# A change to a kernel

A Trainium2 kernel in raw Bass. Each change is traced through the code before it is run; then its result is given, and at the end why.

## The inputs

From the reference program:

~~~python
kernel_name = 'mk_recurrent_d1_jaxref_r8_1667d9'
~~~

The reference program's inputs, by name, type and shape:

~~~text
L0_attn_hidden_states: float32 [2, 1024, 256]
L0_attn_in_proj_w: float32 [1344, 256]
L0_attn_conv_w: float32 [768, 4]
L0_attn_conv_b: float32 [768]
L0_attn_dt_bias: float32 [64]
L0_attn_A_log: float32 [64]
L0_attn_D: float32 [64]
L0_attn_norm_w: float32 [512]
L0_attn_out_proj_w: float32 [256, 512]
L0_ffn_router_w: float32 [256, 8]
L0_ffn_gate_w: float32 [8, 256, 512]
L0_ffn_up_w: float32 [8, 256, 512]
L0_ffn_down_w: float32 [8, 512, 256]
~~~

## The kernel

This version passes the check below. Parts that the changes do not touch are left out, as marked.

~~~python
from contextlib import ExitStack
import concourse.bass as bass
import numpy as np
from concourse import mybir
FP32 = mybir.dt.float32
I32 = mybir.dt.int32
U32 = mybir.dt.uint32
ALU = mybir.AluOpType
ACT = mybir.ActivationFunctionType
AX = mybir.AxisListType
P = 128
BATCH, SEQ, DM = 2, 1024, 256
DIN, HEADS, HD, NST, KC = 512, 64, 8, 128, 4
EXPERTS, DFF = 8, 512
EPS = 1e-5
TOK = BATCH * SEQ
TILES = TOK // P
TB = SEQ // P
GT = 4
GROUPS = TILES // GT
GW = GT * P
QB = TB // GT
DK = DM // P
HB = DIN // P
XB = HB + 2
LEVELS = 7
SUF, PRE, NEXT = LEVELS - 1, LEVELS, LEVELS + 1
SLOTS = NEXT + 1
XSLOTS = SUF + 1
M_PRE, M_NEXT, M_SAME = LEVELS - 1, LEVELS, LEVELS + 1
MAPS = LEVELS + 2
KF = DFF // P
NT = TILES + EXPERTS - 1
WE = DK * DFF * 2 + KF * DM
RW = HEADS + EXPERTS
XW = DM + 2
FXN = 4
CB = 4
RING = 4
C_ID, C_SUM, C_ONE, C_TRI, C_SHIFT = 0, 1, SLOTS + 1, SLOTS + 2, SLOTS + 3
C_MASK = C_SHIFT + 1
N_CONST = C_MASK + LEVELS - 1
D_BASE = 16
V_BIAS, V_ALOG, V_D = 0, HEADS, 2 * HEADS
LOG1P_DEGREE = 9
def constant_matrices():
    k, t = np.arange(P)[:, None], np.arange(P)[None, :]
    mats = [k == t]
    for lev in range(1, LEVELS):
        same = (k >> lev) == (t >> lev)
        mats.append(same & np.where((t >> lev) & 1, k <= t, k > t))
    mats += [k > t, k <= t, k == t + 1, k >= 0 * t, k < t, t == k + 1]
    for lev in range(1, LEVELS):
        mats.append(((k >> lev) & 1 == 0) & ((t >> lev) & 1 == 1) & ((k >> lev + 1) == (t >> lev + 1)))
    return np.stack([m.astype(np.float32) for m in mats], axis=1)
def log1p_coefficients():
    cheb = np.polynomial.chebyshev.Chebyshev.interpolate(
        lambda u: np.log1p(u) / u, LOG1P_DEGREE, domain=[0, 1])
    power = cheb.convert(kind=np.polynomial.Polynomial, domain=[-1, 1], window=[-1, 1])
    return [float(c) for c in power(np.polynomial.Polynomial([0.5, 1.0])).coef]
CHUNKS = {"conv": (1, 0), "pair": (3, 0), "head": (1, 1), "norm": (0, 0), "mid": (0, 5), "turn": (3, 0),
          "tail": (1, 0)}
def steps_of(last):
    cut = [0, 5, 9, 10, HB + XB]
    steps = []
    for u in range(TB):
        if u < GT or not last:
            steps += [("conv", u // GT + 1, i) for i in range(cut[u % GT], cut[u % GT + 1])]
        ahead = u + 1 < TB or not last
        if ahead:
            steps += [("pair", u + 1, 0)] * (u % 2) + [("head", u + 1, 0)]
        steps += [("norm", u - 1, 0)] * (u > 0) + [("mid", u, 0)]
        if ahead:
            steps.append(("turn", u + 1, 0))
        steps += [("tail", u - 1, 0)] * (u > 0)
    return steps + [("norm", TB - 1, 0), ("tail", TB - 1, 0)]
def numbered(steps, a, d):
    out = []
    for step in steps:
        out.append((*step, a, d))
        a, d = a + CHUNKS[step[0]][0], d + CHUNKS[step[0]][1]
    return out, a, d
def schedule():
    body, a_batch, d_batch = numbered(steps_of(False), 0, 0)
    last, a_last, d_last = numbered(steps_of(True), 0, 0)
    places = []
    for steps in (body, last):
        where = {(kind, u): (a, d) for kind, u, i, a, d in steps}
        for kind, u, i, a, d in body:
            if kind != "conv" and (u in (TB - 1, TB - 2) or u == TB):
                where[kind, u - TB] = (a - a_batch, d - d_batch)
        places.append(where)
    first = [("pair", 0, 0, *places[0]["pair", 0]), ("head", 0, 0, *places[0]["head", 0]),
             ("turn", 0, 0, *places[0]["turn", 0])]
    blocks = HB + XB
    a0, d0 = first[0][3] - blocks, first[1][4]
    first = [("conv", 0, i, a0 + i, d0) for i in range(blocks)] + first
    return first, body, last, places, (a_batch, d_batch), (a_last, d_last), (-a0, -d0)
def mixer_moe_kernel(nc, x_in, w_main, w_dr, conv_c, head_v, norm_c, w_out, w_gate, w_up, w_down,
                     consts, out):
    START, BODY, LAST, PLACES, (A_BATCH, D_BATCH), (A_LAST, D_LAST), (A_AHEAD, D_AHEAD) = schedule()
    assert A_BATCH % RING == 0 and D_BATCH % RING == 0
    A_P1 = 4 * GROUPS
    A_OFF, D_OFF = A_P1 + A_AHEAD, D_BASE + D_AHEAD
    A_END = A_OFF + (BATCH - 1) * A_BATCH + A_LAST
    D_END = D_OFF + (BATCH - 1) * D_BATCH + D_LAST
    A_SKIP = -PLACES[0]["turn", 0][0] - CHUNKS["turn"][0]
    D_SKIP = D_AHEAD - CHUNKS["head"][1]
    COEF = log1p_coefficients()
    x_dram = x_in.rearrange("(t p) d -> p t d", p=P)
    out_dram = out.rearrange("(t p) d -> p t d", p=P)
    xs_dram = nc.dram_tensor("x_by_expert", [NT * P, XW], FP32).ap()
    g_dram = nc.dram_tensor("gate_rows", [TOK + 1, DM], FP32).ap()
    o_dram = nc.dram_tensor("mixer_rows", [TOK, DM], FP32).ap()
# ... lines 115 to 117 left out
    with ExitStack() as ctx:
        def sb(name, cols, dt=FP32):
            return ctx.enter_context(nc.sbuf_tensor(name, [P, cols], dt))
        def sem(name):
            return ctx.enter_context(nc.semaphore(name))
        CONST = sb("CONST", N_CONST * P)[:, :].rearrange("p (m t) -> p m t", m=N_CONST)
        W_MAIN = sb("W_MAIN", DK * 2 * (DIN + P))[:, :].rearrange("p (k n) -> p k n", k=DK)
        W_DR = sb("W_DR", DK * RW)[:, :].rearrange("p (k n) -> p k n", k=DK)
        CONVC = sb("CONVC", XB * 5)[:, :].rearrange("p (b j) -> p b j", j=5)
        HEADV = sb("HEADV", 3 * HEADS)
        NORMC = sb("NORMC", HB)
        W_OUT = sb("W_OUT", HB * DM)[:, :].rearrange("p (b n) -> p b n", b=HB)
        DT = sb("DT", TILES * HEADS)
        DA = sb("DA", TILES * HEADS)
        PROB = sb("PROB", TILES)
        POS = sb("POS", TILES, U32)
        EXPERT_OF = sb("EXPERT_OF", NT + 1, I32)
        VARS = sb("VARS", TILES)
        RNORM = sb("RNORM", TILES)
        MHALF = sb("MHALF", TILES)
        EA = sb("EA", HEADS)
        ZERO = sb("ZERO", XW)[:, :]
        ARENA_COLS = 41740
        ARENA = sb("ARENA", ARENA_COLS)
        EARLY = 4
        WEXP_FLAT = ARENA[:, FXN * XW:FXN * XW + EXPERTS * WE]
        WEXP = WEXP_FLAT.rearrange("p (e c) -> p e c", e=EXPERTS)
        place = [0]
        def part(cols):
            at = place[0]
            place[0] += cols
            assert place[0] <= ARENA_COLS, place[0]
            return ARENA[:, at:at + cols]
        XNT = part(DK * TOK).rearrange("p (k t) -> p k t", k=DK)
        RAW = [part(KC - 1 + GW) for _ in range(CB)]
        HIST = part(XB * (KC - 1)).rearrange("p (b j) -> p b j", b=XB)
        ACC = [part(GW) for _ in range(CB)]
        TH = [raw[:, 0:GW] for raw in RAW]
        XBC, GATE = [], []
        for _ in range(QB):
            XBC.append(part(XB * GW).rearrange("p (b t) -> p b t", b=XB))
            GATE.append(part(HB * GW).rearrange("p (b t) -> p b t", b=HB))
            if len(GATE) == 1:
                assert place[0] >= FXN * XW + EARLY * WE
        conv_end = place[0]
        XS = [part(XSLOTS * DIN).rearrange("p (l c) -> p l c", l=XSLOTS) for _ in range(2)]
        E = [part(SLOTS * P).rearrange("p (l r h) -> p l r h", l=SLOTS, r=2) for _ in range(2)]
        ETOT = [part(HEADS) for _ in range(4)]
        E2 = [part(XSLOTS * HEADS).rearrange("p (l h) -> p l h", l=XSLOTS) for _ in range(2)]
        GM = [part((LEVELS - 1) * P).rearrange("p (l t) -> p l t", l=LEVELS - 1) for _ in range(2)]
        GD = part(2)
        GJUNK = part(2 * P)
        W0 = [part(P) for _ in range(2)]
        W1 = [part(P) for _ in range(2)]
        ET = [part(MAPS * P).rearrange("p (l t) -> p l t", l=MAPS) for _ in range(2)]
        Y = [part(DIN).rearrange("p (b t) -> p b t", b=HB) for _ in range(2)]
        PR = [part(DIN if i == LEVELS % 3 else DIN // 2) for i in range(3)]
        HG = [part(DIN).rearrange("p (b t) -> p b t", b=HB) for _ in range(2)]
        SQS = [part(P) for _ in range(2)]
        SQ = [part(DIN).rearrange("p (b t) -> p b t", b=HB) for _ in range(2)]
        S = part(DIN)
        S1 = part(DIN)
        BT = [part(P) for _ in range(2)]
        XT = [part(DIN) for _ in range(2)]
        O = [part(DM) for _ in range(2)]
        place[0] = conv_end
        X = part(TILES * XW).rearrange("p (t d) -> p t d", d=XW)
        XN = X
        XNS = [part(GT * DM).rearrange("p (c d) -> p c d", c=GT) for _ in range(2)]
        XTS = [part(GT * DM).rearrange("p (c k t) -> p c k t", c=GT, k=DK) for _ in range(2)]
        STATS = part(TILES * 6).rearrange("p (t s) -> p t s", t=TILES)
        MV = part(TILES * 2).rearrange("p (t s) -> p t s", t=TILES)
        VE = part(TILES)
        RS = part(TILES)
        DTR = part(TILES * RW)
        SP_V = part(TILES * HEADS)
        SP_U = part(TILES * HEADS)
        SP_W = part(TILES * HEADS)
        SP_P = part(TILES * HEADS)
        TE = TILES * EXPERTS
        SIG, R1, R2, HOT, RANK, TOTS = (part(TE) for _ in range(6))
        CUM = [part(TE), part(TE)]
        IOTA, IOTAF = part(EXPERTS), part(EXPERTS)
        IOTAT, IOTATF = part(NT * EXPERTS), part(NT * EXPERTS)
        FIRST = part(TILES)
        CNTI, CNTS = part(EXPERTS).bitcast(I32), part(EXPERTS).bitcast(I32)
        CNTF, BASE128 = part(EXPERTS), part(EXPERTS)
        ENDS = [part(EXPERTS), part(EXPERTS)]
        LE = part(NT * EXPERTS)
        EXF = part(NT)
        POSF = part(TILES)
        IOTAK = part(TILES)
        place[0] = 0
        FX = [part(XW) for _ in range(FXN)]
        place[0] = FXN * XW + EXPERTS * WE
        FXT = [part(DM).rearrange("p (k t) -> p k t", k=DK) for _ in range(2)]
        FT = [part(DFF) for _ in range(2)]
        FG = [part(DFF) for _ in range(2)]
        FH = [part(DFF) for _ in range(2)]
        FHT = [part(DFF).rearrange("p (k t) -> p k t", k=KF) for _ in range(2)]
        TZ = [part(DM) for _ in range(2)]
        FY = [part(DM) for _ in range(2)]
        TOKENS = part(NT).bitcast(U32)
        IDX_SEEN = part(1)
        IDX = [part(1).bitcast(U32) for _ in range(2)]
        ZX = part(TILES * DM)
        ZO = part(TILES * DM)
        place[0] = 0
        ZF = part(TILES * DM)
        BA = [ctx.enter_context(nc.psum_tensor(f"BA{i}", [P, 512], FP32)) for i in range(RING)]
        BD = [ctx.enter_context(nc.psum_tensor(f"BD{i}", [P, 512], FP32)) for i in range(RING)]
        def sems(names):
            return [sem(n) for n in names.split()]
# ... lines 231 to 238 left out
        v_ready, rank_written, routed, scattered, w_out_scaled, taps_halved = sems(
            "v_ready rank_written routed scattered w_out_scaled taps_halved")
        conv_done, taps_done, tanh_done = sems("conv_done taps_done tanh_done")
        e2_ready, x_scaled, s1_ready, y0_ready = sems("e2_ready x_scaled s1_ready y0_ready")
        w0_ready, hg_ready, sq_made, sq_ready, p_chain, y_chain = sems(
# ... lines 244 to 257 left out
        block = ctx.enter_context(nc.Block())
        def ident():
            return CONST[:, C_ID, :]
        def odd(ap, lev):
            m = 1 << lev
            if len(ap.shape) == 2:
                return ap.rearrange("p (q o m) -> p q o m", o=2, m=m)[:, :, 1, :]
            return ap.rearrange("p b (q o m) -> p b q o m", o=2, m=m)[:, :, :, 1, :]
        BX, BG, BU, BH = ([BA[0], BD[0]], [BA[1], BD[1]], [BA[2], BD[2]], [BA[3], BD[3]])
        BLOCKS = HB + XB
        Z_CHUNKS = (LEVELS - 1) // 2
        OFF, NEW = Z_CHUNKS, Z_CHUNKS + 1
        def a_no(b, i):
            return b * A_BATCH + (A_OFF + i)
        def d_no(b, i):
            return b * D_BATCH + (D_OFF + i)
        def bank_of_a(i):
            return BA[(A_OFF + i) % RING]
        def bank_of_d(i):
            return BD[(D_OFF + i) % RING]
        def skipped(u, count):
            return count if u == 0 else 0
        def run_first(step):
            for s in START[:CB - 1]:
                step(0, PLACES[0], *s)
        def run(engine, step, between=lambda n: None):
            for n, s in enumerate(START[CB - 1:]):
                step(0, PLACES[0], *s)
                between(n)
            with engine.Fori(0, BATCH - 1) as b:
                for s in BODY:
                    step(b, PLACES[0], *s)
            for s in LAST:
                step(BATCH - 1, PLACES[1], *s)
        def cols_of(u):
            return slice((u % GT) * P, (u % GT + 1) * P)
        def heads_of(ap, b, u):
            return ap[:, bass.ds(b * (TB * HEADS) + u * HEADS, HEADS)]
        def load_expert(e):
            signal = expert_loaded[e]
            nc.sync.dma_start(WEXP[:, e, 0:DK * DFF].rearrange("p (k n) -> p k n", k=DK),
                            w_gate[e].rearrange("(k p) n -> p k n", p=P)).then_inc(signal, 16)
            nc.sync.dma_start(WEXP[:, e, DK * DFF:2 * DK * DFF].rearrange("p (k n) -> p k n", k=DK),
                            w_up[e].rearrange("(k p) n -> p k n", p=P)).then_inc(signal, 16)
            nc.sync.dma_start(WEXP[:, e, 2 * DK * DFF:].rearrange("p (k n) -> p k n", k=KF),
                            w_down[e].rearrange("(k p) n -> p k n", p=P)).then_inc(signal, 16)
        @block.sync
        def _(sp):
# ... lines 306 to 322 left out
            def store_mixer(b, where, u):
                sp.wait_ge(a_moved, a_no(b, where["tail", u][0]) + (RING + 1))
                sp.dma_start(o_tiles[:, bass.ds(b * TB + u, 1), :], O[u % 2].unsqueeze(1)).then_inc(o_stored[u % 2], 16)
            with sp.Fori(0, BATCH - 1) as b:
                for u in range(TB):
                    store_mixer(b, PLACES[0], u)
            for u in range(TB):
                store_mixer(BATCH - 1, PLACES[1], u)
                if u == GT:
                    sp.wait_ge(hg_ready, 2 + (BATCH - 1) * TB + GT)
                    sp.wait_ge(scattered, 16 * TILES)
                    for k in range(FXN):
# ... lines 335 to 339 left out
            for e in range(EARLY, EXPERTS):
                load_expert(e)
            def load_x(k, slot):
                sp.wait_ge(fh_ready, k - (FXN - 1))
                sp.dma_start(FX[slot].unsqueeze(1), xs_tiles[:, bass.ds(k, 1), :]).then_inc(fx_loaded[slot], 16)
            with sp.Fori(1, NT // FXN) as i:
                for slot in range(FXN):
# ... lines 347 to 359 left out
        def _(pool):
# ... lines 361 to 384 left out
            pool.wait_ge(da_ready, 1)
            def pool_step(b, where, kind, u, _, a0, d0):
                if kind == "mid":
                    par, q, tile = u % 2, u // GT, b * TB + u
# ... lines 389 to 396 left out
                    for slot in range(XSLOTS):
                        chunk = slot // 2 if slot < SUF else NEW
                        pool.wait_ge(d_moved, d_no(b, where["mid", u - 2][1] + chunk) + (RING + 1))
                        nc.gpsimd.tensor_tensor(
                            out=XS[par][:, slot, :].rearrange("p (a h) -> p a h", a=HD),
# ... lines 402 to 405 left out
                    nc.gpsimd.tensor_tensor(
                        out=Y[par], in0=XBC[q % QB][:, 0:HB, cols_of(u)],
                        in1=ET[par][:, M_SAME, :].unsqueeze(1).to_broadcast([P, HB, P]),
                        op=ALU.mult).then_inc(y0_ready, 1)
                    pool.wait_ge(d_moved, d_no(b, where["mid", u - 1][1] + NEW) + (RING + 1))
                    if u == 0:
                        zero = ZERO[:, 0:DM].unsqueeze(1).to_broadcast([P, DIN // DM, DM])
# ... lines 413 to 429 left out
            def scatter_y(k, par):
                pool.wait_ge(token_kept, k + 1)
                nc.gpsimd.tensor_tensor(out=IDX[par], in0=TOKENS[:, bass.ds(k, 1)], in1=ZERO[:, 0:1].bitcast(U32),
                                        op=ALU.add).then_inc(idx_made, 1)
                pool.wait_ge(fy_ready, k + 5)
                if not (isinstance(k, int) and k == 0):
                    pool.wait_ge(fy_stored, k * 16)
                pool.wait_ge(idx_made, k + 1)
                nc.gpsimd.tensor_tensor(out=IDX_SEEN, in0=ZERO[:, 0:1], in1=ZERO[:, 0:1], op=ALU.add)
                pool.indirect_dma_start(
                    out=g_dram, out_offset=bass.IndirectOffsetOnAxis(ap=IDX[par], axis=0),
                    in_=FY[par], in_offset=None).then_inc(fy_stored, 16)
            HALF = NT // 4 * 2
# ... lines 443 to 465 left out
        def _(act):
# ... lines 467 to 482 left out
                        nc.scalar.activation(DTR[:, bass.ds(g * (GT * RW) + 2 * h * RW, 2 * RW)],
                                             BA[2 + h][:, 0:2 * RW], ACT.Copy).then_inc(a_moved, 1)
            act.wait_ge(consts_in, 16 * 5)
            nc.scalar.activation(EA[:, :], HEADV[:, V_ALOG:V_ALOG + HEADS], ACT.Exp).then_inc(ea_ready, 1)
            act.wait_ge(a_moved, RING + A_P1)
            nc.scalar.activation(SIG.rearrange("p (t e) -> p t e", e=EXPERTS),
                                 DTR.rearrange("p (t c) -> p t c", c=RW)[:, :, HEADS:], ACT.Exp,
                                 scale=-1.0).then_inc(sig_ready, 1)
            def conv_block(b, q, i, a0):
                par, blk = (q * BLOCKS + i) % CB, i - HB
                bank = bank_of_a(a0)
                act.wait_ge(a_written, a_no(b, a0) + 1)
                act.wait_ge(conv_done, b * (QB * BLOCKS) + (q * BLOCKS + i + 1))
                if i < HB:
                    nc.scalar.activation(TH[par], bank[:, :], ACT.Tanh, scale=0.5)
                    nc.scalar.activation(ACC[par], bank[:, :], ACT.Copy).then_inc(a_moved, 1)
                    return
                before = HIST[:, blk, :] if q % QB else ZERO[:, 0:KC - 1]
                nc.scalar.activation(RAW[par][:, 0:KC - 1], before, ACT.Copy)
                nc.scalar.activation(RAW[par][:, KC - 1:], bank[:, :], ACT.Copy)
                ins = nc.scalar.activation(ACC[par], bank[:, :], ACT.Identity, scale=CONVC[:, blk, KC - 1:KC],
                                           bias=CONVC[:, blk, KC:KC + 1])
                if q % QB == 0:
                    ins = nc.scalar.activation(HIST[:, blk, :], bank[:, GW - (KC - 1):GW], ACT.Copy)
                ins.then_inc(a_moved, 1)
            def conv_tanh(b, q, i):
                act.wait_ge(taps_done, b * (QB * XB) + (q * XB + i - HB + 1))
                nc.scalar.activation(TH[(q * BLOCKS + i) % CB], ACC[(q * BLOCKS + i) % CB], ACT.Tanh).then_inc(tanh_done, 1)
            def act_step(b, where, kind, u, i, a0, d0):
                par, tile = u % 2, b * TB + u
                if kind == "conv":
                    conv_block(b, u, i, a0)
                    if i > HB:
                        conv_tanh(b, u, i - 1)
                    if i == BLOCKS - 1:
                        conv_tanh(b, u, i)
                if kind == "pair":
                    act.wait_ge(e2_ready, tile + 2)
                    for j in range(2):
                        act.wait_ge(a_written, a_no(b, a0 + j) + 1)
                        sums = bank_of_a(a0 + j)[:, :].rearrange("p (l c h) -> p l c h", c=2, h=HEADS)
                        for c in range(2):
                            ins = nc.scalar.activation(
                                E[c][:, 4 * j:4 * j + 4, :, :],
                                sums[:, :, c, :].unsqueeze(2).to_broadcast([P, 4, 2, HEADS]), ACT.Exp)
                        ins.then_inc(a_moved, 1)
                    act.wait_ge(a_written, a_no(b, a0 + 2) + 1)
                    bank = bank_of_a(a0 + 2)
                    for c in range(2):
                        nc.scalar.activation(
                            E[c][:, NEXT, :, :],
                            bank[:, c * HEADS:(c + 1) * HEADS].unsqueeze(1).to_broadcast([P, 2, HEADS]), ACT.Exp)
                        ins = nc.scalar.activation(ETOT[u % 4 + c], bank[:, (2 + c) * HEADS:(3 + c) * HEADS], ACT.Exp)
                    ins.then_inc(a_moved, 1)
                if kind == "head":
                    act.wait_ge(s1_ready, tile + 1)
                    act.wait_ge(a_written, a_no(b, a0) + 1)
                    nc.scalar.activation(XT[par], bank_of_a(a0)[:, :], ACT.Copy).then_inc(a_moved, 1)
                if kind == "turn":
                    act.wait_ge(hg_ready, tile + 1)
                    for j in range(2):
                        act.wait_ge(a_written, a_no(b, a0 + j) + 1)
                        nc.scalar.activation(ET[par][:, 4 * j:4 * j + 4, :],
                                             bank_of_a(a0 + j)[:, :].rearrange("p (l t) -> p l t", l=4),
                                             ACT.Copy).then_inc(a_moved, 1)
                    act.wait_ge(a_written, a_no(b, a0 + 2) + 1)
                    bank = bank_of_a(a0 + 2)
                    nc.scalar.activation(BT[par], bank[:, 0:P], ACT.Copy)
                    nc.scalar.activation(ET[par][:, M_SAME, :], bank[:, P:2 * P], ACT.Copy).then_inc(
                        a_moved, 1 + skipped(u, A_SKIP))
                if kind == "norm":
                    act.wait_ge(hg_ready, tile + 3)
                    act.wait_ge(sq_ready, tile + 1)
                    nc.scalar.activation(SQ[par], HG[par], ACT.Square).then_inc(sq_made, 1)
                if kind == "tail":
                    act.wait_ge(a_written, a_no(b, a0) + 1)
                    act.wait_ge(o_stored[par], b * (8 * TB) + (16 * (u // 2) + 16))
                    nc.scalar.activation(VARS[:, bass.ds(tile, 1)], bank_of_a(a0)[:, DM:DM + 1], ACT.Copy)
                    nc.scalar.activation(O[par], bank_of_a(a0)[:, 0:DM], ACT.Copy).then_inc(a_moved, 1)
            act.wait_ge(taps_halved, 1)
            act.wait_ge(zero_made, 1)
# ... lines 564 to 567 left out
            nc.scalar.activation(SP_U, SP_U, ACT.Exp, scale=-1.0).then_inc(u_ready, 1)
            for blk in range(HB):
                ins = nc.scalar.activation(W_OUT[:, blk, :], W_OUT[:, blk, :], ACT.Copy, scale=NORMC[:, blk:blk + 1])
            ins.then_inc(w_out_scaled, 1)
            run(act, act_step)
            def gate(k, par):
                act.wait_ge(fg_full, k + 1)
                nc.scalar.activation(FT[par], BG[par][:, :], ACT.Tanh, scale=0.5)
                nc.scalar.activation(FG[par], BG[par][:, :], ACT.Copy).then_inc(ft_ready, 1)
            def turned(k, par):
                act.wait_ge(fxt_full, k + 1)
                nc.scalar.activation(FXT[par], BX[par][:, 0:DM].rearrange("p (k t) -> p k t", k=DK),
                                     ACT.Copy).then_inc(fxt_ready, 1)
            def hidden(k, par):
                act.wait_ge(fht_full, k + 1)
                nc.scalar.activation(FHT[par], BH[par][:, :].rearrange("p (k t) -> p k t", k=KF),
                                     ACT.Copy).then_inc(fht_ready, 1)
            def output(k, par):
                act.wait_ge(fy_full, k + 1)
                nc.scalar.activation(TZ[par], BX[par][:, DM:2 * DM], ACT.Tanh, scale=0.5).then_inc(tz_ready, 1)
            turned(0, 0)
            gate(0, 0)
# ... lines 590 to 607 left out
        def _(pe):
# ... lines 609 to 627 left out
            def pe_step(b, where, kind, u, i, a0, d0):
                par, tile, q = u % 2, b * TB + u, u // GT
                def bank_a(j):
                    pe.wait_ge(a_moved, a_no(b, a0 + j) + 1)
                    return bank_of_a(a0 + j)
                def bank_d(j):
                    pe.wait_ge(d_moved, d_no(b, d0 + j) + 1)
                    return bank_of_d(d0 + j)
                if kind == "conv":
                    bank = bank_a(0)
                    for k in range(DK):
# ... lines 639 to 641 left out
                    ins.then_inc(a_written, 1)
                if kind == "pair":
                    if u == 0:
                        pe.wait_ge(da_ready, 1)
                    da = DA[:, bass.ds(b * (TB * HEADS) + u * HEADS, 2 * HEADS)]
                    for j in range(2):
                        bank = bank_a(j)
                        for slot in range(4 * j, 4 * j + 4):
                            ins = nc.tensor.matmul(bank[:, (slot % 4) * 2 * HEADS:(slot % 4 + 1) * 2 * HEADS],
                                                   lhsT=CONST[:, C_SUM + slot, :], rhs=da, start=True, stop=True)
                        ins.then_inc(a_written, 1)
                    bank = bank_a(2)
                    for j, m in enumerate((C_SUM + NEXT, C_ONE)):
                        ins = nc.tensor.matmul(bank[:, j * 2 * HEADS:(j + 1) * 2 * HEADS], lhsT=CONST[:, m, :],
                                               rhs=da, start=True, stop=True)
                    ins.then_inc(a_written, 1)
                if kind == "head":
                    pe.wait_ge(conv_done, b * (QB * BLOCKS) + (CB + (q + 1) * BLOCKS))
                    bank = bank_d(0)
                    nc.tensor.matmul(bank[:, 0:P], lhsT=XBC[q % QB][:, HB, cols_of(u)],
                                     rhs=XBC[q % QB][:, HB + 1, cols_of(u)], start=True,
                                     stop=True).then_inc(d_written, 1 + skipped(u, D_SKIP))
                    bank = bank_a(0)
                    for blk in range(HB):
                        ins = nc.tensor.transpose(bank[:, blk * P:(blk + 1) * P], XBC[q % QB][:, blk, cols_of(u)], ident())
                    ins.then_inc(a_written, 1)
                if kind == "turn":
                    pe.wait_ge(a_moved, a_no(b, where["pair", u - par][0] + 2) + (RING + 1))
                    by_token = [E[par][:, slot, :, :].rearrange("p r h -> p (r h)")
                                for slot in [*range(LEVELS - 1), PRE]] + [W1[par]]
                    for j in range(2):
                        bank = bank_a(j)
# ... lines 674 to 678 left out
                    bank = bank_a(2)
                    nc.tensor.transpose(bank[:, 0:P], XBC[q % QB][:, HB, cols_of(u)], ident())
                    nc.tensor.transpose(bank[:, P:2 * P], W0[par], ident()).then_inc(
                        a_written, 1 + skipped(u, A_SKIP))
                if kind == "mid":
                    for lev in range(1, LEVELS):
                        if lev % 2 == 1:
                            bank = bank_d(lev // 2)
                        pe.wait_ge(x_scaled, tile * XSLOTS + lev)
                        for blk in range(HB):
                            at = ((lev - 1) % 2) * HB * 64 + blk * 64
                            ins = nc.tensor.matmul(bank[:, at:at + 64], lhsT=XS[par][:, lev - 1, blk * P:(blk + 1) * P],
                                                   rhs=odd(GM[par][:, lev - 1, :], lev), start=True, stop=True)
                        if lev % 2 == 0:
                            ins.then_inc(d_written, 1)
                    bank = bank_d(OFF)
                    state = S1 if u == 0 else S
                    if u == 0:
                        pe.wait_ge(s1_ready, tile + 3)
                    else:
                        pe.wait_ge(d_moved, d_no(b, where["mid", u - 1][1] + NEW) + (RING + 1))
                    for blk in range(HB):
                        ins = nc.tensor.matmul(bank[:, blk * P:(blk + 1) * P], lhsT=state[:, blk * P:(blk + 1) * P],
                                               rhs=XBC[q % QB][:, HB + 1, cols_of(u)], start=True, stop=True)
                    ins.then_inc(d_written, 1)
                    bank = bank_d(NEW)
                    pe.wait_ge(x_scaled, (tile + 1) * XSLOTS)
                    pe.wait_ge(a_moved, a_no(b, where["turn", u][0] + 2) + (RING + 1))
                    nc.tensor.matmul(bank[:, :], lhsT=BT[par], rhs=XS[par][:, SUF, :], start=True,
                                     stop=True).then_inc(d_written, 1)
                if kind == "tail":
                    bank = bank_a(0)
                    if u == 0:
                        pe.wait_ge(w_out_scaled, 1)
                    pe.wait_ge(hg_ready, tile + 3)
                    for blk in range(HB):
                        nc.tensor.matmul(bank[:, 0:DM], lhsT=HG[par][:, blk, :], rhs=W_OUT[:, blk, :],
                                         start=(blk == 0), stop=(blk == HB - 1))
                    pe.wait_ge(sq_ready, tile + 3)
                    nc.tensor.matmul(bank[:, DM:DM + 1], lhsT=SQS[par], rhs=CONST[:, C_ONE, 0:1], start=True,
# ... lines 719 to 728 left out
            pe.wait_ge(d_moved, RING + D_END)
            def turn(k, par, slot, loads):
                pe.wait_ge(fx_loaded[slot], loads)
                pe.wait_ge(fy_ready, k + 1)
                for j in range(DK):
                    ins = nc.tensor.transpose(BX[par][:, j * P:(j + 1) * P], FX[slot][:, j * P:(j + 1) * P], ident())
                ins.then_inc(fxt_full, 1)
            def gate_up(k, par):
                e = pe.value_load(EXPERT_OF[0:1, bass.ds(k, 1)], min_val=0, max_val=EXPERTS - 1)
                pe.wait_ge(experts_in, e + 1)
                pe.wait_ge(fxt_ready, k + 1)
                for at, bank, full in ((0, BG[par], fg_full), (DK * DFF, BU[par], fu_full)):
                    for j in range(DK):
                        ins = nc.tensor.matmul(bank[:, :], lhsT=FXT[par][:, j, :],
                                               rhs=WEXP_FLAT[:, bass.ds(e * WE + (at + j * DFF), DFF)],
                                               start=(j == 0), stop=(j == DK - 1))
                    ins.then_inc(full, 1)
            def hidden(k, par):
                pe.wait_ge(fh_ready, k + 1)
                for j in range(KF):
                    ins = nc.tensor.transpose(BH[par][:, j * P:(j + 1) * P], FH[par][:, j * P:(j + 1) * P], ident())
                ins.then_inc(fht_full, 1)
            def down(k, par):
                e = pe.value_load(EXPERT_OF[0:1, bass.ds(k, 1)], min_val=0, max_val=EXPERTS - 1)
                pe.wait_ge(fht_ready, k + 1)
                for j in range(KF):
                    ins = nc.tensor.matmul(BX[par][:, DM:2 * DM], lhsT=FHT[par][:, j, :],
                                           rhs=WEXP_FLAT[:, bass.ds(e * WE + (2 * DK * DFF + j * DM), DM)],
                                           start=(j == 0), stop=(j == KF - 1))
                ins.then_inc(fy_full, 1)
# ... lines 759 to 779 left out
        def _(dve):
            chain = [0]
            def link(ins):
                chain[0] += 1
                ins.then_inc(dve_chain, 1)
                dve.wait_ge(dve_chain, chain[0])
            def tt(out, a, b, op):
                return nc.vector.tensor_tensor(out=out, in0=a, in1=b, op=op)
# ... lines 788 to 816 left out
            def by_expert(ap):
                return ap.rearrange("p (t e) -> p t e", e=EXPERTS)
            def over_tiles(ap):
                return ap.unsqueeze(1).to_broadcast([P, TILES, EXPERTS])
            def over_experts(ap):
                return ap.unsqueeze(2).to_broadcast([P, TILES, EXPERTS])
# ... lines 823 to 839 left out
            V = SP_V.rearrange("p (t h) -> p t h", h=HEADS)
# ... lines 841 to 875 left out
            def then(ins):
                chain[0] += 1
                ins.then_inc(dve_chain, 1)
            def softplus(n):
                for k in (2 * n, 2 * n + 1):
# ... lines 881 to 896 left out
                    elif k == LOG1P_DEGREE + 2:
                        then(nc.vector.scalar_tensor_tensor(out=DT[:, :], in0=SP_V, scalar=0.0, in1=SP_P,
                                                            op0=ALU.max, op1=ALU.add))
                    else:
                        dve.wait_ge(ea_ready, 1)
                        nc.vector.scalar_tensor_tensor(
                            out=DA[:, :].rearrange("p (t h) -> p t h", h=HEADS),
                            in0=DT[:, :].rearrange("p (t h) -> p t h", h=HEADS), scalar=-1.0,
                            in1=EA[:, :].unsqueeze(1).to_broadcast([P, TILES, HEADS]), op0=ALU.mult,
                            op1=ALU.mult).then_inc(da_ready, 1)
            def taps(b, q, i, a0):
                par, blk = (q * BLOCKS + i) % CB, i - HB
                dve.wait_ge(a_moved, a_no(b, a0) + (RING + 1))
                for j in range(KC - 2, -1, -1):
                    ins = nc.vector.scalar_tensor_tensor(out=ACC[par], in0=RAW[par][:, j:j + GW],
                                                         scalar=CONVC[:, blk, j:j + 1], in1=ACC[par],
                                                         op0=ALU.mult, op1=ALU.add)
                    if j > 0:
                        ins.then_inc(conv_chain, 1)
                        dve.wait_ge(conv_chain, b * (QB * XB * 2) + ((q * XB + blk) * 2 + (KC - 1 - j)))
                ins.then_inc(taps_done, 1)
            def conv_silu(b, q, i):
                dve.wait_ge(tanh_done, b * (QB * XB) + (q * XB + i - HB + 1))
                nc.vector.scalar_tensor_tensor(out=XBC[q % QB][:, i - HB, :], in0=TH[(q * BLOCKS + i) % CB],
                                               scalar=1.0, in1=ACC[(q * BLOCKS + i) % CB],
                                               op0=ALU.add, op1=ALU.mult).then_inc(conv_done, 1)
            def dve_step(b, where, kind, u, i, a0, d0):
                par, tile, q = u % 2, b * TB + u, u // GT
                if kind == "conv" and i == 0 and u > 0:
                    dve.wait_ge(hg_ready, b * TB + ((u - 1) * GT + 2))
                if kind == "conv" and i < HB:
                    slot = (u * BLOCKS + i) % CB
                    dve.wait_ge(a_moved, a_no(b, a0) + (RING + 1))
                    nc.vector.scalar_tensor_tensor(out=GATE[u % QB][:, i, :], in0=TH[slot], scalar=1.0,
                                                   in1=ACC[slot], op0=ALU.add, op1=ALU.mult).then_inc(conv_done, 1)
                if kind == "conv" and i >= HB:
                    taps(b, u, i, a0)
                    if i > HB:
                        conv_silu(b, u, i - 1)
                    if i == BLOCKS - 1:
                        conv_silu(b, u, i)
                if kind == "head":
                    dve.wait_ge(d_written, d_no(b, d0) - (D_BASE - 1))
                    bank = bank_of_d(d0)
                    for j, m in enumerate((C_ID, C_SHIFT)):
                        nc.vector.tensor_tensor_reduce(
# ... lines 943 to 956 left out
                if kind == "mid":
                    dve.wait_ge(a_moved, a_no(b, where["turn", u][0] + 1) + (RING + 1))
                    def taken(j):
                        return d_no(b, d0 + j) + (RING + 1)
                    def products(lev):
                        return PR[lev % 3][:, 0:HB * 64]
                    def scale(lev):
                        if lev == 0:
                            pairs = XBC[q % QB][:, 0:HB, cols_of(u)].rearrange("p b (q o) -> p b q o", o=2)[:, :, :, 0]
                            decay = ET[par][:, M_NEXT, :].rearrange("p (q o) -> p q o", o=2)[:, :, 0]
                            tt(products(0).rearrange("p (b q) -> p b q", b=HB), pairs,
                               decay.unsqueeze(1).to_broadcast([P, HB, 64]), ALU.mult).then_inc(p_chain, 1)
                            return
                        if lev % 2 == 1:
                            dve.wait_ge(d_written, d_no(b, d0 + lev // 2) - (D_BASE - 1))
                        m = 1 << lev
                        shape = [P, HB, 64 // m, m]
                        at = ((lev - 1) % 2) * HB * 64
                        z = bank_of_d(d0 + (lev - 1) // 2)[:, at:at + HB * 64].rearrange(
                            "p (b q m) -> p b q m", b=HB, m=m)
                        ins = tt(products(lev).rearrange("p (b q m) -> p b q m", b=HB, m=m), z,
                                 odd(ET[par][:, lev - 1, :], lev).unsqueeze(1).to_broadcast(shape), ALU.mult)
                        ins.then_inc(d_moved if lev % 2 == 0 else p_chain, 1)
                    def add(lev):
                        if lev % 2 == 0 and lev > 0:
                            dve.wait_ge(d_moved, taken((lev - 1) // 2))
                        else:
                            dve.wait_ge(p_chain, tile * P_TILE + ((lev + 1) // 2 + 1))
                        if lev == 0:
                            dve.wait_ge(y0_ready, tile + 1)
                        else:
                            dve.wait_ge(y_chain, tile * Y_TILE + lev)
                        m = 1 << lev
# ... lines 990 to 992 left out
                    P_TILE, Y_TILE = (LEVELS + 1) // 2, LEVELS + 1
                    scale(0)
                    for lev in range(1, LEVELS):
                        scale(lev)
                        add(lev - 1)
                    dve.wait_ge(d_written, d_no(b, d0 + OFF) - (D_BASE - 1))
                    tt(PR[LEVELS % 3].rearrange("p (b t) -> p b t", b=HB),
                       bank_of_d(d0 + OFF)[:, :].rearrange("p (b t) -> p b t", b=HB),
                       ET[par][:, M_PRE, :].unsqueeze(1).to_broadcast([P, HB, P]), ALU.mult).then_inc(d_moved, 1)
                    add(LEVELS - 1)
                    dve.wait_ge(d_moved, taken(OFF))
                    dve.wait_ge(y_chain, tile * Y_TILE + LEVELS)
                    tt(Y[par], Y[par], PR[LEVELS % 3].rearrange("p (b t) -> p b t", b=HB), ALU.add).then_inc(y_chain, 1)
                    dve.wait_ge(d_written, d_no(b, d0 + NEW) - (D_BASE - 1))
                    dve.wait_ge(s1_ready, tile + 3)
                    tt(S, bank_of_d(d0 + NEW)[:, :], S1, ALU.add).then_inc(d_moved, 1)
                    dve.wait_ge(y_chain, (tile + 1) * Y_TILE)
                    dve.wait_ge(a_moved, a_no(b, where["tail", u - 2][0]) + (RING + 1))
                    tt(HG[par], Y[par], GATE[q % QB][:, :, cols_of(u)], ALU.mult).then_inc(hg_ready, 1)
                if kind == "norm":
                    dve.wait_ge(sq_made, tile + 1)
                    dve.wait_ge(a_moved, a_no(b, where["tail", u - 2][0]) + (RING + 1))
                    nc.vector.tensor_reduce(SQS[par], SQ[par].rearrange("p b t -> p t b"), AX.X,
                                            ALU.add).then_inc(sq_ready, 1)
            run_first(dve_step)
            run(dve, dve_step, softplus)
            dve.wait_ge(a_moved, RING + A_END)
            nc.vector.tensor_scalar(RNORM[:, :], VARS[:, :], 16 * 0.25 / DIN, 16 * EPS, ALU.mult, ALU.add).then_inc(rn_var, 1)
            dve.sem_inc(fy_ready, 4)
            def expert_half(k, par, slot):
                dve.wait_ge(ft_ready, k + 1)
                nc.vector.scalar_tensor_tensor(out=FG[par], in0=FT[par], scalar=1.0, in1=FG[par],
                                               op0=ALU.add, op1=ALU.mult).then_inc(fa_ready, 1)
                nc.vector.tensor_copy(TOKENS[:, bass.ds(k, 1)], FX[slot][:, DM:DM + 1]).then_inc(token_kept, 1)
                dve.wait_ge(fu_full, k + 1)
                dve.wait_ge(fa_ready, k + 1)
                nc.vector.scalar_tensor_tensor(out=FH[par], in0=BU[par][:, :], scalar=FX[slot][:, DM + 1:XW], in1=FG[par],
                                               op0=ALU.mult, op1=ALU.mult).then_inc(fh_ready, 1)
            def expert_output(k, par):
                dve.wait_ge(tz_ready, k + 1)
                if not isinstance(k, int) or k >= 2:
                    dve.wait_ge(fy_stored, (k - 1) * 16)
                nc.vector.scalar_tensor_tensor(out=FY[par], in0=TZ[par], scalar=1.0, in1=BX[par][:, DM:2 * DM],
                                               op0=ALU.add, op1=ALU.mult).then_inc(fy_ready, 1)
# ... lines 1037 to 1056 left out
def kernel(**inputs):
    import concourse.bacc as bacc
    from concourse.bass_utils import run_bass_kernel_spmd
    def get(name):
        return np.ascontiguousarray(inputs[name])
    def by_p(a):
        return a.reshape(HEADS, HD, *a.shape[1:]).swapaxes(0, 1).reshape(a.shape)
    w_in = get("L0_attn_in_proj_w")
    gate, x, bc, dt = w_in[:DIN], w_in[DIN:2 * DIN], w_in[2 * DIN:2 * DIN + 2 * NST], w_in[2 * DIN + 2 * NST:]
    conv = np.concatenate([get("L0_attn_conv_w"), get("L0_attn_conv_b")[:, None]], axis=1)
    conv = np.concatenate([by_p(conv[:DIN]), conv[DIN:]])
    arrays = {
        "x": get("L0_attn_hidden_states").reshape(TOK, DM),
        "w_main": np.concatenate([by_p(gate), by_p(x), bc]).T,
        "w_dr": np.concatenate([dt.T, get("L0_ffn_router_w")], axis=1),
        "conv_c": conv.reshape(XB, P, KC + 1).transpose(1, 0, 2).reshape(P, XB * (KC + 1)),
        "head_v": np.concatenate([get("L0_attn_dt_bias"), get("L0_attn_A_log"), get("L0_attn_D")])[None],
        "norm_c": by_p(get("L0_attn_norm_w")).reshape(HB, P).T,
# ... lines 1075 to 1082 left out
    args = [nc.dram_tensor(f"in_{n}", a.shape, FP32, kind="ExternalInput").ap() for n, a in arrays.items()]
    out = nc.dram_tensor("out_0_dram", [TOK, DM], FP32, kind="ExternalOutput").ap()
# ... lines 1085 to 1088 left out
~~~

## The check

Each version is built for the chip and then run in the instruction-level simulator with its race detector on. The run must end, and the outputs must be finite and agree with the reference within bounds. A version can fail by a data race, a semaphore race, a deadlock, NaN or inf, wrong values, a read of memory that it has not written, or a refusal by the build. The simulator fills memory that was never written with NaN and refuses most reads of bytes that still belong to an earlier tile.

## Change 1, to the kernel above

~~~diff
--- before.py
+++ after.py
@@ -58,20 +58,26 @@
         lambda u: np.log1p(u) / u, LOG1P_DEGREE, domain=[0, 1])
     power = cheb.convert(kind=np.polynomial.Polynomial, domain=[-1, 1], window=[-1, 1])
     return [float(c) for c in power(np.polynomial.Polynomial([0.5, 1.0])).coef]
+BLOCKS = HB + XB
+CUT = [0, 3, 4, 6]
 CHUNKS = {"conv": (1, 0), "pair": (3, 0), "head": (1, 1), "norm": (0, 0), "mid": (0, 5), "turn": (3, 0),
           "tail": (1, 0)}
 def steps_of(last):
-    cut = [0, 5, 9, 10, HB + XB]
+    cut = CUT + [BLOCKS]
+    order = [*range(HB, BLOCKS), *range(HB)]
     steps = []
     for u in range(TB):
+        conv = []
         if u < GT or not last:
-            steps += [("conv", u // GT + 1, i) for i in range(cut[u % GT], cut[u % GT + 1])]
+            conv = [("conv", u // GT + 1, i) for i in order[cut[u % GT]:cut[u % GT + 1]]]
         ahead = u + 1 < TB or not last
         if ahead:
             steps += [("pair", u + 1, 0)] * (u % 2) + [("head", u + 1, 0)]
-        steps += [("norm", u - 1, 0)] * (u > 0) + [("mid", u, 0)]
+        early = u + 1 < TB
+        steps += conv * early + [("norm", u - 1, 0)] * (u > 0) + [("mid", u, 0)]
         if ahead:
             steps.append(("turn", u + 1, 0))
+        steps += conv * (not early)
         steps += [("tail", u - 1, 0)] * (u > 0)
     return steps + [("norm", TB - 1, 0), ("tail", TB - 1, 0)]
 def numbered(steps, a, d):
@@ -92,9 +98,8 @@
         places.append(where)
     first = [("pair", 0, 0, *places[0]["pair", 0]), ("head", 0, 0, *places[0]["head", 0]),
              ("turn", 0, 0, *places[0]["turn", 0])]
-    blocks = HB + XB
-    a0, d0 = first[0][3] - blocks, first[1][4]
-    first = [("conv", 0, i, a0 + i, d0) for i in range(blocks)] + first
+    a0, d0 = first[0][3] - BLOCKS, first[1][4]
+    first = [("conv", 0, i, a0 + i, d0) for i in range(BLOCKS)] + first
     return first, body, last, places, (a_batch, d_batch), (a_last, d_last), (-a0, -d0)
 def mixer_moe_kernel(nc, x_in, w_main, w_dr, conv_c, head_v, norm_c, w_out, w_gate, w_up, w_down,
                      consts, out):
@@ -264,7 +269,6 @@
                 return ap.rearrange("p (q o m) -> p q o m", o=2, m=m)[:, :, 1, :]
             return ap.rearrange("p b (q o m) -> p b q o m", o=2, m=m)[:, :, :, 1, :]
         BX, BG, BU, BH = ([BA[0], BD[0]], [BA[1], BD[1]], [BA[2], BD[2]], [BA[3], BD[3]])
-        BLOCKS = HB + XB
         Z_CHUNKS = (LEVELS - 1) // 2
         OFF, NEW = Z_CHUNKS, Z_CHUNKS + 1
         def a_no(b, i):
@@ -275,6 +279,8 @@
             return BA[(A_OFF + i) % RING]
         def bank_of_d(i):
             return BD[(D_OFF + i) % RING]
+        def place_of(q, i):
+            return q * BLOCKS + (i if q == 0 else (i - HB) % BLOCKS)
         def skipped(u, count):
             return count if u == 0 else 0
         def run_first(step):
@@ -489,10 +495,10 @@
                                  DTR.rearrange("p (t c) -> p t c", c=RW)[:, :, HEADS:], ACT.Exp,
                                  scale=-1.0).then_inc(sig_ready, 1)
             def conv_block(b, q, i, a0):
-                par, blk = (q * BLOCKS + i) % CB, i - HB
+                par, blk = place_of(q, i) % CB, i - HB
                 bank = bank_of_a(a0)
                 act.wait_ge(a_written, a_no(b, a0) + 1)
-                act.wait_ge(conv_done, b * (QB * BLOCKS) + (q * BLOCKS + i + 1))
+                act.wait_ge(conv_done, b * (QB * BLOCKS) + (place_of(q, i) + 1))
                 if i < HB:
                     nc.scalar.activation(TH[par], bank[:, :], ACT.Tanh, scale=0.5)
                     nc.scalar.activation(ACC[par], bank[:, :], ACT.Copy).then_inc(a_moved, 1)
@@ -507,7 +513,7 @@
                 ins.then_inc(a_moved, 1)
             def conv_tanh(b, q, i):
                 act.wait_ge(taps_done, b * (QB * XB) + (q * XB + i - HB + 1))
-                nc.scalar.activation(TH[(q * BLOCKS + i) % CB], ACC[(q * BLOCKS + i) % CB], ACT.Tanh).then_inc(tanh_done, 1)
+                nc.scalar.activation(TH[place_of(q, i) % CB], ACC[place_of(q, i) % CB], ACT.Tanh).then_inc(tanh_done, 1)
             def act_step(b, where, kind, u, i, a0, d0):
                 par, tile = u % 2, b * TB + u
                 if kind == "conv":
@@ -656,7 +662,7 @@
                                                rhs=da, start=True, stop=True)
                     ins.then_inc(a_written, 1)
                 if kind == "head":
-                    pe.wait_ge(conv_done, b * (QB * BLOCKS) + (CB + (q + 1) * BLOCKS))
+                    pe.wait_ge(conv_done, b * (QB * BLOCKS) + (CB + q * BLOCKS + (BLOCKS if u == 0 else XB)))
                     bank = bank_d(0)
                     nc.tensor.matmul(bank[:, 0:P], lhsT=XBC[q % QB][:, HB, cols_of(u)],
                                      rhs=XBC[q % QB][:, HB + 1, cols_of(u)], start=True,
@@ -905,7 +911,7 @@
                             in1=EA[:, :].unsqueeze(1).to_broadcast([P, TILES, HEADS]), op0=ALU.mult,
                             op1=ALU.mult).then_inc(da_ready, 1)
             def taps(b, q, i, a0):
-                par, blk = (q * BLOCKS + i) % CB, i - HB
+                par, blk = place_of(q, i) % CB, i - HB
                 dve.wait_ge(a_moved, a_no(b, a0) + (RING + 1))
                 for j in range(KC - 2, -1, -1):
                     ins = nc.vector.scalar_tensor_tensor(out=ACC[par], in0=RAW[par][:, j:j + GW],
@@ -917,15 +923,15 @@
                 ins.then_inc(taps_done, 1)
             def conv_silu(b, q, i):
                 dve.wait_ge(tanh_done, b * (QB * XB) + (q * XB + i - HB + 1))
-                nc.vector.scalar_tensor_tensor(out=XBC[q % QB][:, i - HB, :], in0=TH[(q * BLOCKS + i) % CB],
-                                               scalar=1.0, in1=ACC[(q * BLOCKS + i) % CB],
+                nc.vector.scalar_tensor_tensor(out=XBC[q % QB][:, i - HB, :], in0=TH[place_of(q, i) % CB],
+                                               scalar=1.0, in1=ACC[place_of(q, i) % CB],
                                                op0=ALU.add, op1=ALU.mult).then_inc(conv_done, 1)
             def dve_step(b, where, kind, u, i, a0, d0):
                 par, tile, q = u % 2, b * TB + u, u // GT
-                if kind == "conv" and i == 0 and u > 0:
+                if kind == "conv" and i == HB and u > 0:
                     dve.wait_ge(hg_ready, b * TB + ((u - 1) * GT + 2))
                 if kind == "conv" and i < HB:
-                    slot = (u * BLOCKS + i) % CB
+                    slot = place_of(u, i) % CB
                     dve.wait_ge(a_moved, a_no(b, a0) + (RING + 1))
                     nc.vector.scalar_tensor_tensor(out=GATE[u % QB][:, i, :], in0=TH[slot], scalar=1.0,
                                                    in1=ACC[slot], op0=ALU.add, op1=ALU.mult).then_inc(conv_done, 1)
@@ -1007,6 +1013,7 @@
                     dve.wait_ge(s1_ready, tile + 3)
                     tt(S, bank_of_d(d0 + NEW)[:, :], S1, ALU.add).then_inc(d_moved, 1)
                     dve.wait_ge(y_chain, (tile + 1) * Y_TILE)
+                    dve.wait_ge(conv_done, b * (QB * BLOCKS) + (CB + (q + 1) * BLOCKS))
                     dve.wait_ge(a_moved, a_no(b, where["tail", u - 2][0]) + (RING + 1))
                     tt(HG[par], Y[par], GATE[q % QB][:, :, cols_of(u)], ALU.mult).then_inc(hg_ready, 1)
                 if kind == "norm":
~~~

### Trace

1. The diff, hunk by hunk.
 - `CUT = [0, 3, 4, 6]`, module-level `BLOCKS`, and `order` 4..9,0..3: conv blocks of groups after the first run x/B/C first, gate last. Conv moves behind pair/head, and at u=7 behind turn. This alters A chunk numbers and BA banks.
 - `first` uses `BLOCKS`; the local `BLOCKS` is removed.
 - `place_of(q, i)` is new. It sets slots of `RAW`/`TH`/`ACC` and `conv_done` counts in ACT `conv_block`, `conv_tanh`, and DVE `taps`, `conv_silu` and the gate branch.
 - The PE head wait on `conv_done` drops to XB blocks unless u is 0.
 - The DVE guard on `hg_ready` moves from `i == 0` to `i == HB`.
 - A new DVE wait on `conv_done` precedes HG.

2. Chunk counts. HB=4, XB=6, BLOCKS=10. One body has 20 conv, 4 pairs (12), 8 heads, 8 turns (24) and 8 tails: A_BATCH=72. D_BATCH=8+40=48. Both are multiples of 4, so the assertion holds. `cut` is [0,3,4,6,10]: u%4=0 gives 4,5,6; 1 gives 7; 2 gives 8,9; 3 gives 0..3. `cut[u % GT + 1]` stays in range.

3. Does the lead-in still line up? The body ends with pair8(3), head8, mid7, turn8(3), conv(4), tail6, tail7. Relative to the next batch: tail7=-1, tail6=-2, conv -6..-3, turn -9..-7, head -10, pair -13..-11. START begins at -23, so A_AHEAD=23, A_OFF=39 and START's first chunk is 16=A_P1. A_SKIP=9-3=6. It was 2, and A_AHEAD was 19, so banks keep their residue.
 A skip larger than RING deserves a check. Before the last turn-0 chunk, `a_moved` is RING+A_OFF-7=A_OFF-3; after its `1 + 6` it is A_OFF+4. PE chunk 0 waits for A_OFF+1 and is met only then, with every earlier bank evacuated. DVE mid 0 needs turn chunk 1: A_OFF-8+5=A_OFF-3, met exactly. Tail -2 needs A_OFF+3 and tail -1 needs A_OFF+4, both met. PE and ACT use the same `skipped(u, A_SKIP)`.

4. D numbering. Conv carries no D chunk; head8 then mid7 leave D_AHEAD=6 and D_SKIP=5 as before.

5. Do slots and counts follow the execution order? START is natural order with place i. Group 1: i=4→10, ..., 9→15, 0→16, ..., 3→19. Group 2: 20..29, which equals batch b+1's group 0 because the batch factor is 20 and 20%4=0. DVE emits `conv_done` in place order: silu(i-1) follows taps(i), and at i=9 both 8 and 9 are finished before gate 0. ACT's wait for place+1, against the CB lead that the final count `CB + ...` shows, means place-4 is finished: exactly the slot's previous user. Tanh, taps and chain counters index by blk, and blk still runs 0..5 within each group.

6. Could HIST be overtaken? ACT writes HIST[blk] in START at place blk+4 and reads it in group 1 at place 10+blk. The read follows `conv_done` for place 6+blk, which DVE could reach only past `a_moved` of the writer. Later groups are 10 places apart. Ordered.

7. PE head's weaker wait. Head(4) at u=3 waits for 4+10+6=20: places 0..15, the x, B and C blocks of group 1, issued through u=2. Head(8) waits for 30: places 20..25, issued by u=6. Head(1) in batch 0 waits for only 10, which by itself would cover just places 0..5 of the natural START order, leaving blocks 6..9 open. Head(0) on the same PE stream has already waited for `CB + BLOCKS`=14, and the count never falls, so blocks 6..9 are complete. In batch 1, head(1) asks for 30, already met by head(8).

8. GATE read before it is written? The head wait formerly covered gates. HG for u=4 now follows the new wait 4+20=24, so places 16..19 are done; DVE issues them at u=3 before mid 3. For batch 1, u=0 the wait is 20+14=34: places 20..29, whose gates DVE issues at u=7 after mid 7. For batch 0, u=0 it is 14. The DVE never waits there for an increment that stands later in its own stream.

9. Overwrite of XBC and GATE. Group 1 starts at i=4, u=0 after `hg_ready` b*8+2: all the previous batch's tiles, given the lead of 2. That wait also precedes GATE[1] writes at u=3. Group 2 starts at u=4 after b*8+6: tiles 0..3 finished. Tile 3's HG comes after S was made from NEW, whose PE matmul waited for all `x_scaled` and came after OFF's read of C; Y came through `y0_ready`. Thus PE, Pool and DVE readers of XBC[0] are behind the guard. HG reads of GATE[0] are too.

10. Can the moved conv make a cycle? At step u, ACT runs head(u+1), conv, norm, turn. ACT head waits for `s1_ready` of tile u-1, needing Pool's mid u-1 and DVE's mid u-2, not this conv. ACT then waits `taps_done` from DVE, which arrives after mid u-1; that mid needs PE mid u-1 and turn(u-1), issued earlier. PE head(u+1) needs only conv of step u-1. At u=3 gates need places 12..15, finished at u=2. At u=7 ACT gates need 22..25 and turn(8) needs tile 6's HG; DVE's mid 7 needs nothing from ACT's later conv. Tail(6) on PE follows the conv chunks that ACT evacuates. No cycle.

11. PSUM. Banks are still handed over by `a_moved`/`a_written` on every chunk; ACT alone reads conv banks. DVE gate reads TH and ACC only.

12. Expert loads over the arena. SP, after storing tile 4 of the last batch, waits for `hg_ready` 14 and overwrites XNT, RAW, ACC, XBC[0] and GATE[0]. Storing tile 4 follows ACT tail, PE tail, and HG of tile 4, which stands behind `conv_done` 20+24=44: every conv. The new wait keeps this chain at 44, the count that the PE head wait of tile 4 asked for before the change.

13. Early scratch overlays. ACT head(1) now runs before conv of group 1. XT lies past Y, which itself starts 15234 columns beyond `conv_end`, while the phase-1 scratch ends near 15343; XT is far outside. GM[1] and W0[1], W1[1] overlay softplus scratch. DVE head(1) waits for PE, which passed `da_ready` in pair 0, so those reads are over. Same for E and ETOT.

14. Left-out lines: parts of `dve_step` head, `pe_step` conv and turn, and `pool_step`. They are not altered; the conv matmul there takes i and the chunk number from its arguments, presumably. Nothing printed needs them changed.

15. Weighing. No race, stale read or cycle was found. The riskiest new access is HG reading GATE at u=4, since PE no longer waits for gates; `dve.wait_ge(conv_done, b * (QB * BLOCKS) + (CB + (q + 1) * BLOCKS))` closes it. The second risk, head(1) with a count of 10, is closed by head(0)'s 14. The forecast is a pass.

Verdict before the run: it passes the check (chance of passing: 87 in 100).

### Result

The version passed the check.

## Why change 1 passed

A near version deadlocked:

~~~text
DeadlockException: Deadlock detected!
simulate(): machine quiescent with 22 timeline(s) still parked — deadlock:
  core 0 I-1091: parked on SemWait { wait: SyncWait { sync_type: semaphore, id: 100, ant_name: Some("a_written"), wait_mode: sem_ge_imm, wait_value: Some(35), wait_reg: None }, receive_overhead_ns: 8 }
  core 0 I-1848: parked on SemWait { wait: SyncWait { sync_type: semaphore, id: 101, ant_name: Some("a_moved"), wait_mode: sem_ge_imm, wait_value: Some(35), wait_reg: None }, receive_overhead_ns: 29 }
[cut]
~~~

From that version to this one:

~~~diff
--- before.py
+++ after.py
@@ -74,7 +74,9 @@
         if ahead:
             steps += [("pair", u + 1, 0)] * (u % 2) + [("head", u + 1, 0)]
-        steps += conv + [("norm", u - 1, 0)] * (u > 0) + [("mid", u, 0)]
+        early = u + 1 < TB
+        steps += conv * early + [("norm", u - 1, 0)] * (u > 0) + [("mid", u, 0)]
         if ahead:
             steps.append(("turn", u + 1, 0))
+        steps += conv * (not early)
         steps += [("tail", u - 1, 0)] * (u > 0)
     return steps + [("norm", TB - 1, 0), ("tail", TB - 1, 0)]
~~~

`START` replays only conv, pair, head and turn. The chunk numbers of pair, head and turn are copied from the end of `BODY`, and the ten conv chunks are numbered back from pair 0. Their A chunks must therefore be gapless, because the only catch-up increment is `1 + skipped(u, A_SKIP)` on the last chunk of turn 0.

`steps += conv * (not early)` keeps them gapless. The body ends pair -13..-11, head -10, turn -9..-7, conv -6..-3, tails -2 and -1. `A_SKIP` is 9-3=6, which covers the four conv chunks and two tails after turn.

In the near version the last four convs stood between head and turn: head -10, conv -9..-6, turn -5..-3. `A_SKIP` was 2 and nothing counted the four missing chunks. With `A_OFF` 39, head is chunk 29, so `a_written` stops at 30 and `a_moved` at 4+30=34. Turn 0 is chunk 34. PE's `bank_a(0)` asks `a_moved` for 35, and ACT asks `a_written` for 35. The message shows both waits with value 35. It names no engine, so the pair is likely PE and ACT at turn 0.

The rule comes from the code and the message: each replayed chunk number needs every lower number to have been counted.

On a chip. No chip run of this version is shown, and a pass in the simulator leaves that open.

The trace in hindsight. The forecast was right. Step 3 decided it. Its places (head -10, turn -9..-7, `A_SKIP` 6) recount correctly, and so do A_OFF-3 and A_OFF+4. It tested the waits after turn 0 but did not state that head and turn must be adjacent in `START`. Turn 0's own `bank_a(0)` wait holds: it needs A_OFF-8, and `a_moved` is A_OFF-5 after head. That is the risk the near version met. Step 14 leaves the left-out conv matmul at "presumably". Step 10 leans on left-out Pool lines for `s1_ready`. For the simulator, the pass settles both, and the gate and head-count doubts of steps 7 and 8 as well.

To carry over. When a schedule change moves steps whose chunk numbers a prologue copies, list the prologue's numbers in order. Check that each gap is counted by some increment before the first wait beyond it.
